# A change to a kernel

A Trainium2 kernel in raw Bass. Each change is traced through the code before it is run; then its result is given, and at the end why.

## The inputs

From the reference program:

~~~python
kernel_name = 'mk_flamingo_gated_d1_seqx_r4_226f30'
~~~

The reference program's inputs, by name, type and shape:

~~~text
x: float32 [4, 512, 256]
ctx_1024: float32 [4, 512, 256]
fside_BxSx3_0: float32 [4, 512, 3]
g_xattn: float32 [1]
g_ffn: float32 [1]
L0_xattn_Wq: float32 [256, 256]
L0_xattn_bq: float32 [256]
L0_xattn_Wk: float32 [256, 256]
L0_xattn_bk: float32 [256]
L0_xattn_Wv: float32 [256, 256]
L0_xattn_bv: float32 [256]
L0_xattn_Wo: float32 [256, 256]
L0_xattn_bo: float32 [256]
L0_xattn_dist_emb: float32 [33, 16]
L0_ffn_gate_w: float32 [16, 256]
L0_ffn_w1: float32 [16, 256, 128]
L0_ffn_w3: float32 [16, 256, 128]
L0_ffn_w2: float32 [16, 128, 256]
~~~

## The kernel

This version passes the check below. Parts that the changes do not touch are left out, as marked.

~~~python
from contextlib import ExitStack
import numpy as np
import concourse.bass as bass
from concourse import mybir
ALU = mybir.AluOpType
ACT = mybir.ActivationFunctionType
F32 = mybir.dt.float32
BF16 = mybir.dt.bfloat16
F16 = mybir.dt.float16
I32 = mybir.dt.int32
AX = mybir.AxisListType
RMAX = bass.bass_isa.ReduceOp.max
P = 128
B, S, D = 4, 512, 256
H, HD = 16, 16
NT = S // P
C = D // P
G = 4
NG = H // G
STEPS = B * NG
BINS = 32
FAR = 1e30
E, TOPK, INTER = 16, 4, 128
PARTS = 3
QPART = [0, 0, 1, 0, 2, 1]
KPART = [0, 1, 0, 2, 0, 1]
NPROD = len(QPART)
ROWS = NPROD * HD
NSLOT = 8
NROWS = ROWS + PARTS * NSLOT
KROWS = NROWS + PARTS
STACK_DMAS = 2 * NPROD + PARTS + 1
EPS = 1e-5
XS, WS = 64.0, 16.0
QSCALE = 1.0 / float(np.sqrt(HD))
NP_RING = 8
NE = G * NT
NM = 8
def step_units():
    order = []
    for i in range(NM // 2):
        order += [("e", 3 * i), ("e", 3 * i + 1), ("m", 2 * i), ("e", 3 * i + 2), ("m", 2 * i + 1)]
    return order + [("t", 0)] + [("e", e) for e in range(3 * NM // 2, NE)]
def extras(s):
    b, g = divmod(s, NG)
    if s == -1:
        return [("xT", 0), ("q", 0), ("k", 0), ("rk", 0), ("nr", 0)]
    out = []
    if g == 0:
        out.append(("v", b))
        if b >= 2:
            out.append(("sc", b - 2))
    if g == 1:
        if b + 1 < B:
            out.append(("xT", b + 1))
        if b >= 1:
            out.append(("wo", b - 1))
    if g == 2:
        if b + 1 < B:
            out.append(("rk", b + 1))
        if b >= 1:
            out.append(("nT", b - 1))
        if b + 1 < B:
            out += [("q", b + 1), ("k", b + 1), ("nr", b + 1)]
    if g == 3 and b >= 1:
        out.append(("lg", b - 1))
    return out
LATE = {0: [("sc", B - 2), ("wo", B - 1)], 2: [("nT", B - 1)], 3: [("lg", B - 1)], 6: [("sc", B - 1)]}
def ring_order():
    order = list(extras(-1)) + [("m", 0)] * NM + [("t", 0)]
    for s in range(STEPS):
        order += extras(s)
        if s + 1 < STEPS:
            order += [("m", s + 1)] * NM + [("t", s + 1)]
    for n in range(B * E):
        order += [("gu", n)] + LATE.get(n, [])
    return order
RING = {what: n for n, what in enumerate(ring_order())}
def bin_thresholds():
    def binned(d2):
        return np.float32(np.sqrt(d2)) / np.float32(5.0) * np.float32(BINS)
    out = np.zeros((1, BINS + 1), np.float32)
    for j in range(1, BINS + 1):
        t = np.float32((5.0 * j / BINS) ** 2)
        while binned(np.nextafter(t, np.float32(0))) >= j:
            t = np.nextafter(t, np.float32(0))
        while binned(t) < j:
            t = np.nextafter(t, np.float32(np.inf))
        out[0, j] = t
    return out
THRESHOLDS = bin_thresholds()
NEAR = float(THRESHOLDS[0, BINS])
def gated_block(nc, x, ctx_t, pos, pos_cols, g_x, g_f, wq, wk, bqk_cols, wv, bv, wo, bo, emb, emb_rows, gate_t,
                w1, w3, w2, nthr, slots, out_t):
    q_dram = nc.dram_tensor("q_parts", (C, PARTS, P, S), BF16, kind="Internal").ap()
    k_dram = nc.dram_tensor("k_parts", (C, PARTS, P, S), BF16, kind="Internal").ap()
    nq_dram = nc.dram_tensor("near_bias", (PARTS, P, S), BF16, kind="Internal").ap()
    nk_dram = nc.dram_tensor("near_keys", (P, S), BF16, kind="Internal").ap()
    sc_dram = nc.dram_tensor("scores", (E, B * S), F32, kind="Internal").ap()
    with ExitStack() as ctx:
        def sb(name, shape, dt=F32):
            return ctx.enter_context(nc.sbuf_tensor(name, shape, dt))
        def sem(name):
            return ctx.enter_context(nc.semaphore(name))
        W = [ctx.enter_context(nc.psum_tensor(f"W{i}", [P, 1024], F32)) for i in range(2)]
        SC = [ctx.enter_context(nc.psum_tensor(f"SC{i}", [P, S], F32)) for i in range(3)]
        O = ctx.enter_context(nc.psum_tensor("O", [P, S], F32))
        Y = [[SC[0], SC[1]], [SC[2], O]]
# ... lines 109 to 116 left out
        wq_sb, wk_sb, wv_sb = (sb(n, [P, C, D]) for n in ("wq_sb", "wk_sb", "wv_sb"))
# ... lines 118 to 129 left out
        before = sb("before", [P, P])
# ... lines 131 to 136 left out
        V = sb("V", [P, NT * H, 2 * HD])
        mneg = sb("mneg", [P, H, NT])
# ... lines 139 to 147 left out
        d2 = sb("d2", [P, 2, NT, S])
# ... lines 149 to 165 left out
        lg = sb("lg", [P, NT, E])
# ... lines 167 to 182 left out
        def w13(e):
            t = w13a[:, :] if e < 8 else w13b
            return t.rearrange("p (e l m i) -> p e l m i", e=8, l=2, m=4)[:, e % 8]
# ... lines 186 to 191 left out
        in_x = [sem(f"in_x{b}") for b in range(B)]
        stack_in = [sem(f"stack_in{c}") for c in range(C)]
        in_ctx, in_pos, in_qkw, in_bqk, in_vow = (sem(n) for n in "in_ctx in_pos in_qkw in_bqk in_vow".split())
# ... lines 195 to 197 left out
        w_full, w_free = sem("w_full"), sem("w_free")
        idents, wo_zero, ones_set, tabs_done, tg_done, npos_done = (
            sem(n) for n in "idents wo_zero ones_set tabs_done tg_done npos_done".split())
        veps_done, rstd_done, xn_done, yn_done, xb_done = (
            sem(n) for n in "veps_done rstd_done xn_done yn_done xb_done".split())
        qk_full, parts_done, v_done = (
            sem(n) for n in "qk_full parts_done v_done".split())
        parts_out = [sem(f"parts_out{i}") for i in range(2)]
        sq_done, d2_sum, d2_done, ext_done, extr_done, step_done = (
            sem(n) for n in "sq_done d2_sum d2_done ext_done extr_done step_done".split())
        m_done, m_split, m_in, qk_done, granted, exp_done, pv_done = (
            sem(n) for n in "m_done m_split m_in qk_done granted exp_done pv_done".split())
        oT_done, lg_done, lgexp_done, score_done, scT_done, sc_out = (
            sem(n) for n in "oT_done lg_done lgexp_done score_done scT_done sc_out".split())
        whi_done, wlo_done, silu_done, t1_done, act_done, w2_used = (
            sem(n) for n in "whi_done wlo_done silu_done t1_done act_done w2_used".split())
        near_tiles = sem("near_tiles")
        osb_done, out_done = sem("osb_done"), sem("out_done")
        nf_done, sel_done, rows_done, rows_out = (sem(n) for n in "nf_done sel_done rows_done rows_out".split())
        sq_neg = sem("sq_neg")
        dve_chain, pool_chain = sem("dve_chain"), sem("pool_chain")
        block = ctx.enter_context(nc.Block())
        EXPS = STEPS * NE
        def row(ap):
            return ap.rearrange("(o n) -> o n", o=1).broadcast_to([P, ap.shape[0]])
        @block.sync
        def _(sp):
            def load_x(b):
                sp.dma_start(x_sb[:, b * NT:(b + 1) * NT, :],
                             x[b].rearrange("(t p) d -> p t d", p=P)).then_inc(in_x[b], 16)
            def load_ctx(b):
                if b:
                    sp.wait_ge(w_full, RING["v", b - 1] + 1)
                sp.dma_start(cT[:, :, :], ctx_t[:, b * S:(b + 1) * S].rearrange("(c p) s -> p c s", p=P)
                             ).then_inc(in_ctx, 16)
            def load_pos(b):
                if b:
                    sp.wait_ge(sq_done, NT * b)
                sp.dma_start(pos_sb[:, :], pos[b:b + 1, :].broadcast_to([P, S * 3])).then_inc(in_pos, 16)
            def store_parts(b):
                if b:
                    sp.wait_ge(stack_in[1], 16 * STACK_DMAS * b)
                for i in range(2 * C):
                    n = 2 * C * b + i
                    sp.wait_ge(parts_done, n + 1)
                    sp.dma_start((k_dram if i >= C else q_dram)[i % C].rearrange("a p s -> p a s"),
                                 parts[:, n % 2, :, :]).then_inc(parts_out[n % 2], 16)
            def store_rows(b):
                sp.wait_ge(rows_done, b + 1)
                sp.dma_start(nk_dram, selT).then_inc(rows_out, 16)
                sp.dma_start(nq_dram.rearrange("a p s -> p a s"), nparts).then_inc(rows_out, 16)
            def load_stacks(b, c):
                for out in parts_out:
                    sp.wait_ge(out, 16 * C * (b + 1))
                if b:
                    sp.wait_ge(qk_done, NE * ((b - 1) * NG + 2 * c + 2))
                for stack, dram, order in ((Qst, q_dram, QPART), (Kst, k_dram, KPART)):
                    for g in range(NPROD):
# ... lines 256 to 268 left out
            def load_max_rows(s):
                g = s % NG
                sp.wait_ge(m_split, s + 1)
                for i in range(PARTS):
                    sp.dma_start(Qst[NROWS + i:NROWS + i + 1, G * g:G * g + G, :].rearrange(
                        "o h (t q) -> o (h t) q", q=P), mpart[:, g, i, :]).then_inc(m_in, 16)
            def store_scores(b):
                sp.wait_ge(scT_done, b + 1)
                sp.dma_start(sc_dram[:, b * S:(b + 1) * S], scT[:, :]).then_inc(sc_out, 16)
            load_x(0)
            load_ctx(0)
            for w, t in ((wq, wq_sb), (wk, wk_sb)):
                sp.dma_start(t[:, :, :], w.rearrange("(c p) n -> p c n", p=P)).then_inc(in_qkw, 16)
            load_pos(0)
            for b in range(1, B):
# ... lines 284 to 288 left out
            for s in range(-1, STEPS):
                b, g = divmod(s, NG)
                if s >= 0 and b + 1 < B:
                    if g == 1:
                        load_ctx(b + 1)
                        if b + 2 < B:
                            load_pos(b + 2)
                    if g == 2:
# ... lines 297 to 304 left out
            def load_expert(e):
                if e >= 2:
                    sp.wait_ge(wlo_done, e - 1)
                r = raw[:, e % 2, :]
                for i, w in enumerate((w1, w3)):
                    sp.dma_start(r[:, i * D:(i + 1) * D].rearrange("p (c i) -> p c i", c=C),
                                 w[e].rearrange("(c p) i -> p c i", p=P)).then_inc(in_raw[e % 2], 16)
                sp.dma_start(r[:, 2 * D:3 * D], w2[e]).then_inc(in_raw[e % 2], 16)
            def load_scores(n):
                b, e = divmod(n, E)
                if n == 0:
                    sp.wait_ge(qk_done, EXPS)
                if e == 0:
                    sp.wait_ge(sc_out, 16 * (b + 1))
                if n >= 3:
                    sp.wait_ge(t1_done, n - 2)
                sp.dma_start(sbc[:, n % 3, :], sc_dram[e:e + 1, b * S:(b + 1) * S].broadcast_to([P, S])
                             ).then_inc(in_scores[n % 3], 16)
            def store_out(b):
                sp.wait_ge(osb_done, b + 1)
                sp.dma_start(out_t[:, b * S:(b + 1) * S].rearrange("(c p) s -> p c s", p=P),
                             osb[:, :, :]).then_inc(out_done, 16)
# ... lines 327 to 341 left out
        def _(pool):
            links = [0]
            def link(ins):
                links[0] += 1
                ins.then_inc(pool_chain, 1)
                pool.wait_ge(pool_chain, links[0])
# ... lines 348 to 362 left out
            def power():
                powers[0] += 1
                pool.wait_ge(veps_done, powers[0])
                pool.tensor_tensor(rstd[:, :], veps[:, :], nhalf[:, :], ALU.pow).then_inc(rstd_done, 1)
            def split(n):
                pool.wait_ge(qk_full, n + 1)
                if n >= 2:
                    pool.wait_ge(parts_out[n % 2], 16 * (n // 2))
                h, m, l = (parts[:, n % 2, k, :] for k in range(PARTS))
                v = qk32[:, n % 2, :]
                link(pool.tensor_scalar(h, v, 1.0, 1.0, ALU.mult, ALU.mult))
                link(pool.tensor_tensor(v, v, h, ALU.subtract))
                link(pool.tensor_scalar(m, v, 1.0, 1.0, ALU.mult, ALU.mult))
                pool.tensor_tensor(l, v, m, ALU.subtract).then_inc(parts_done, 1)
            def distances(b):
                if b >= 2:
                    pool.wait_ge(step_done, (b - 1) * NG)
                for r in range(NT):
                    n = b * NT + r
                    pool.wait_ge(sq_done, n + 1)
                    o = d2[:, b % 2, r, :]
                    link(pool.tensor_tensor(o, sq[:, 0, :], sq[:, 1, :], ALU.add))
                    pool.tensor_tensor(o, sq[:, 2, :], o, ALU.subtract).then_inc(d2_sum, 1)
                    pool.wait_ge(d2_sum, n + 1)
                    own = o[:, r * P:(r + 1) * P]
                    pool.affine_select(out=own, in_=own, compare_op=ALU.not_equal, fill=-FAR, base=0,
                                       pattern=[[-1, P]], channel_multiplier=1).then_inc(d2_done, 1)
            def reduce_extremes(b):
                pool.wait_ge(ext_done, b + 1)
                pool.partition_all_reduce(extr[:, :], ext[:, :], P, RMAX).then_inc(extr_done, 1)
            def residual(b):
                pool.wait_ge(xn_done, b + 1)
                if b == 0:
                    pool.wait_ge(tabs_done, 1)
                xs = x_sb[:, b * NT:(b + 1) * NT, :]
                pool.tensor_tensor(xs, xs, bo_sb[:, None, :].broadcast_to([P, NT, D]), ALU.add).then_inc(xb_done, 1)
            power()
            distances(0)
            reduce_extremes(0)
            residual(0)
            for s in range(STEPS):
                b, g = divmod(s, NG)
                if g == 0 and b + 1 < B:
                    power()
                    distances(b + 1)
                    residual(b + 1)
                if g == 1:
                    if b >= 1:
                        power()
                    if b + 1 < B:
                        reduce_extremes(b + 1)
                if g == 2 and b + 1 < B:
                    for n in range(2 * C * (b + 1), 2 * C * (b + 2)):
                        split(n)
            for n in range(B * E):
                if n == 1:
                    power()
                pool.wait_ge(silu_done, n + 1)
                pool.wait_ge(in_scores[n % 3], 16 * (n // 3 + 1))
                if n >= 2:
                    pool.wait_ge(act_done, n - 1)
                pool.tensor_tensor(t1[:, n % 2, :], sg[:, n % 2, :], sbc[:, n % 3, :], ALU.mult).then_inc(t1_done, 1)
        @block.scalar
        def _(act):
            act.dma_start(npos[:, :, :], pos_cols).then_inc(in_small, 16)
            act.dma_start(bqk[:, :, :], bqk_cols).then_inc(in_bqk, 16)
            act.dma_start(tg[:, 0:1], row(g_x)).then_inc(in_gates, 16)
            act.dma_start(tg[:, 1:2], row(g_f)).then_inc(in_gates, 16)
# ... lines 431 to 448 left out
            def squares(n):
                act.wait_ge(in_pos, 16 * (n // NT + 1))
                if n:
                    act.wait_ge(d2_sum, n)
                v = pos_sb[:, :].rearrange("p (s a) -> p a s", a=3)
                for a in range(3):
                    ins = nc.scalar.activation(sq[:, a, :], v[:, a, :], ACT.Square, bias=npos[:, n, a:a + 1])
                ins.then_inc(sq_neg, 1)
                act.wait_ge(sq_neg, n + 1)
                nc.scalar.mul(sq[:, 2, :], sq[:, 2, :], -1.0).then_inc(sq_done, 1)
            def router_exp(b):
                act.wait_ge(lg_done, b + 1)
                nc.scalar.activation(pe[:, :, 0:E], lg[:, :, :], ACT.Exp, scale=1.0 / (XS * WS)).then_inc(lgexp_done, 1)
# ... lines 462 to 476 left out
            def split_high(e):
                act.wait_ge(in_raw[e % 2], 48 * (e // 2 + 1))
                if e == 0:
                    act.wait_ge(pv_done, STEPS * NT)
                if e == 8:
                    act.wait_ge(step_done, STEPS)
                nc.scalar.activation(w13(e)[:, 0, :, :], raw[:, e % 2, 0:2 * D].rearrange("p (m i) -> p m i", i=P),
                                     ACT.Copy, scale=WS)
                nc.scalar.activation(w2s[:, e, 0, :], raw[:, e % 2, 2 * D:3 * D], ACT.Copy, scale=WS).then_inc(whi_done, 1)
# ... lines 486 to 498 left out
        def _(dve):
            links, w, norms = [0], [0], [0]
            def link(ins):
                links[0] += 1
                ins.then_inc(dve_chain, 1)
                dve.wait_ge(dve_chain, links[0])
            def slot():
                dve.wait_ge(w_full, w[0] + 1)
                return W[w[0] % 2]
            def used(ins):
                w[0] += 1
                ins.then_inc(w_free, 1)
            def norm_stats(b):
                for t in range(NT):
                    ins = dve.bn_stats(st[:, t, :], x_sb[:, b * NT + t, :])
                link(ins)
                for t in range(NT):
                    ins = dve.bn_aggr(mv[:, t, :], st[:, t, :])
                link(ins)
                dve.tensor_scalar(veps[:, :], mv[:, :, 1], EPS, None, ALU.add).then_inc(veps_done, 1)
            def normalise(b, scale, done):
                norms[0] += 1
                dve.wait_ge(rstd_done, norms[0])
                if scale != 1.0:
                    link(dve.tensor_scalar(rstd[:, :], rstd[:, :], scale, None, ALU.mult))
                for t in range(NT):
                    ins = dve.tensor_scalar(xn[:, t, :], x_sb[:, b * NT + t, :], mv[:, t, 0:1], rstd[:, t:t + 1],
                                            ALU.subtract, ALU.mult)
                ins.then_inc(done, 1)
            def extremes(b):
                dve.wait_ge(d2_done, NT * (b + 1))
                if b:
                    dve.wait_ge(extr_done, b)
                for r in range(NT):
                    ins = dve.max(m8[:, r, :], d2[:, b % 2, r, :])
                link(ins)
                dve.tensor_scalar(nf[:, 0:NT], m8[:, :, 0], -NEAR, None, ALU.is_gt).then_inc(nf_done, 1)
                dve.tensor_reduce(ext[:, 0:1], m8[:, :, 0], AX.X, ALU.max)
                link(dve.scalar_tensor_tensor(out=near8[:, :, :], in0=m8[:, :, :], scalar=-NEAR, in1=m8[:, :, :],
                                              op0=ALU.is_gt, op1=ALU.mult))
                dve.tensor_reduce(ext[:, 1:2], near8[:, :, :], AX.XY, ALU.min, negate=True).then_inc(ext_done, 1)
            many = {}
            def choose_slots(b, t):
                link(dve.tensor_scalar(few[:, 0:1], t[:, NT:NT + 1], NSLOT + 0.5, None, ALU.is_lt))
                link(dve.tensor_scalar(few[:, 1:2], few[:, 0:1], 1.0, None, ALU.is_lt))
                dve.tensor_copy(flags[:, b, 0:1], few[:, 1:2])
                link(dve.tensor_scalar(nslot[:, :], nf[:, 0:NT], few[:, 0:1], None, ALU.mult))
                link(dve.scalar_tensor_tensor(out=nslot[:, :], in0=t[:, 0:NT], scalar=1.0, in1=nslot[:, :],
                                              op0=ALU.add, op1=ALU.mult))
                dve.tensor_tensor(sel.rearrange("p (t n) -> p t n", t=NT), nslot[:, :, None].broadcast_to([P, NT, P]),
                                  slot_of[:, None, :].broadcast_to([P, NT, P]), ALU.is_equal).then_inc(sel_done, 1)
            def near_rows(b, t):
# ... lines 551 to 562 left out
                with dve.If(any_ > 0):
# ... lines 564 to 573 left out
                    split_parts(nparts, brow)
                dve.drain().then_inc(rows_done, 1)
            def split_parts(out, v):
                for i in range(PARTS):
                    dve.tensor_copy(out[:, i, :], v)
                    dve.drain()
                    if i + 1 < PARTS:
                        dve.tensor_tensor(v, v, out[:, i, :], ALU.subtract)
                        dve.drain()
            def correct(tile, b, r, h):
                dist = d2[:, b % 2, bass.ds(r, 1), :].rearrange("p a q -> p (a q)")
                with dve.Fori(1, BINS + 1) as j:
                    dve.tensor_scalar(btmp, dist, nthr_sb[:, bass.ds(j, 1)], gtab[:, bass.ds(j * H + h, 1)],
                                      ALU.is_gt, ALU.mult)
                    dve.drain()
                    dve.tensor_tensor(tile, tile, btmp, ALU.add)
                    dve.drain()
            def row_max(s, qt, pair, tile):
                h = G * (s % NG) + 2 * pair
                out = mneg[:, h:h + 2, bass.ds(qt, 1)].rearrange("p h o -> p (h o)")
                return dve.tensor_reduce(out, tile[:, :].rearrange("p (h k) -> p h k", h=2), AX.X, ALU.max, negate=True)
            def exp_tile(s, e, bank):
                b, g = divmod(s, NG)
                dve.wait_ge(qk_done, e + (s * NE + 1))
                dve.sem_inc(near_tiles, 1)
                correct(SC[bank][:, :], b, e // G, e % G + G * g)
                dve.drain().then_inc(granted, 1)
            def max_slot(s, i, k, base):
                b, g = divmod(s, NG)
                dve.wait_ge(w_full, i * 2 + (base + k + 1))
                dve.sem_inc(near_tiles, 1)
                t = W[(base + k) % 2]
                with dve.If(many[b] > 0):
                    for h in range(2):
                        correct(t[:, h * S:(h + 1) * S], b, i, G * g + 2 * k + h)
                row_max(s, i, k, t)
                dve.drain().then_inc(w_free, 1)
            def grant(s):
                with dve.If(many[s // NG] < 1):
                    dve.sem_inc(granted, NE)
            def units(s):
                b, nb = max(s, 0) // NG, min(s + 1, STEPS - 1) // NG
                base = w[0]
                with dve.If(many[b] + many[nb] > 0):
                    with dve.Fori(0, NM // 2) as i:
                        for k in range(2):
                            if s >= 0:
                                with dve.If(many[b] > 0):
                                    for j in ((0, 1), (2,))[k]:
                                        exp_tile(s, i * 3 + j, (s * NE + j) % 3)
                            if s + 1 < STEPS:
                                max_slot(s + 1, i, k, base)
                with dve.Else():
                    for m in range(NM if s + 1 < STEPS else 0):
                        dve.wait_ge(w_full, base + m + 1)
                        row_max(s + 1, m // 2, m % 2, W[(base + m) % 2]).then_inc(w_free, 1)
                if s + 1 < STEPS:
                    w[0] = base + NM
                    dve.drain().then_inc(m_done, 1)
                    max_parts(s + 1)
                if s >= 0:
                    with dve.If(many[b] > 0):
                        for e in range(3 * NM // 2, NE):
                            exp_tile(s, e, (s * NE + e) % 3)
                if 0 <= s < STEPS - 1:
                    grant(s + 1)
                dve.drain().then_inc(step_done, 1)
            def max_parts(s):
                g = s % NG
                t = slot()[0:H, 0:P]
                link(dve.tensor_copy(mpart[:, g, 0, :], t))
                for i in range(1, PARTS):
                    link(dve.tensor_tensor(mtmp[:, :], t if i == 1 else mtmp[:, :], mpart[:, g, i - 1, :], ALU.subtract))
                    if i + 1 < PARTS:
                        link(dve.tensor_copy(mpart[:, g, i, :], mtmp[:, :]))
                dve.tensor_copy(mpart[:, g, PARTS - 1, :], mtmp[:, :]).then_inc(m_split, 1)
                w[0] += 1
                dve.drain().then_inc(w_free, 1)
            def norm_out(s):
                dve.wait_ge(pv_done, NT * (s + 1))
                q3 = rec[:, :].rearrange("p (q d) -> p q d", d=32)
                link(dve.transpose(rec[:, :], O[:, :]))
                link(dve.reciprocal(rs[:, :], q3[:, :, HD]))
                link(dve.tensor_tensor(q3, q3, rs[:, :, None].broadcast_to([P, S // 32, 32]), ALU.mult))
                dve.transpose(oT[:, s % NG, :], rec[:, :]).then_inc(oT_done, 1)
                dve.wait_ge(oT_done, s + 1)
            def router(b):
                def per_token(v):
                    return v[:, :, None].broadcast_to([P, NT, E])
# ... lines 663 to 680 left out
            def extra(kind, b):
# ... lines 682 to 686 left out
                if kind == "rk":
                    choose_slots(b, t)
                    w[0] += 1
                    dve.drain().then_inc(w_free, 1)
                elif kind == "nr":
                    near_rows(b, t)
                    w[0] += 1
                    dve.drain().then_inc(w_free, 1)
                elif kind == "xT":
                    used(dve.tensor_copy(xnT[:, :, :].rearrange("p c s -> p (c s)"), t[:, :]))
                elif kind == "q" or kind == "k":
                    i = "qk".index(kind)
                    for c in range(C):
                        n = 2 * C * b + C * i + c
                        if n >= 2:
                            dve.wait_ge(parts_done, n - 1)
                        ins = dve.tensor_scalar(qk32[:, n % 2, :], t[:, c * S:(c + 1) * S], bqk[:, i, c:c + 1],
                                                (QSCALE, 1.0)[i], ALU.add, ALU.mult).then_inc(qk_full, 1)
                        if b == 0:
                            if n >= 2:
                                dve.wait_ge(parts_out[n % 2], 16 * (n // 2))
                            dve.drain()
                            split_parts(parts[:, n % 2, :, :], qk32[:, n % 2, :])
                            dve.drain().then_inc(parts_done, 1)
                    w[0] += 1
                    dve.drain().then_inc(w_free, 1)
                elif kind == "v":
                    dve.wait_ge(pv_done, NT * NG * b) if b else dve.wait_ge(ones_set, 1)
                    used(dve.tensor_tensor(V[:, :, 0:HD].rearrange("p (t h) d -> p t h d", t=NT),
                                           t[:, :].rearrange("p (t h d) -> p t h d", t=NT, h=H),
# ... lines 717 to 753 left out
            dve.tensor_tensor(grow[:, 1:], erow[:, 0:BINS], erow[:, 1:BINS + 1], ALU.subtract)
            dve.tensor_scalar(bo_sb[:, :], bo_sb[:, :], tg[:, 0:1], None, ALU.mult).then_inc(tabs_done, 1)
            normalise(0, 1.0, xn_done)
            for h in range(H):
# ... lines 758 to 763 left out
            dve.scalar_tensor_tensor(out=gate_h[:, 1, :, :], in0=gate_sb[:, :, :], scalar=WS, in1=gate_h[:, 0, :, :],
                                     op0=ALU.mult, op1=ALU.subtract).then_inc(tabs_done, 1)
            dve.wait_ge(in_bqk, 16)
            for kind, b in extras(-1):
                if kind == "rk":
                    extremes(0)
                extra(kind, b)
            grant(0)
            units(-1)
            dve.wait_ge(in_vow, 16 * 6)
            for s in range(STEPS):
                b, g = divmod(s, NG)
                for kind, eb in extras(s):
                    extra(kind, eb)
                if s >= 1:
                    norm_out(s - 1)
                if b + 1 < B:
                    if g == 0:
                        dve.wait_ge(in_x[b + 1], 16)
                        norm_stats(b + 1)
                    if g == 1:
                        extremes(b + 1)
                units(s)
                if g == 0 and b + 1 < B:
                    normalise(b + 1, 1.0, xn_done)
                if g == 1 and b >= 1:
                    normalise(b - 1, XS, yn_done)
            def split_low(e):
                dve.wait_ge(whi_done, e + 1)
                r = raw[:, e % 2, :]
                dve.scalar_tensor_tensor(out=w13(e)[:, 1, :, :].rearrange("p m i -> p (m i)"), in0=r[:, 0:2 * D], scalar=WS,
                                         in1=w13(e)[:, 0, :, :].rearrange("p m i -> p (m i)"), op0=ALU.mult, op1=ALU.subtract)
                dve.scalar_tensor_tensor(out=w2s[:, e, 1, :], in0=r[:, 2 * D:3 * D], scalar=WS, in1=w2s[:, e, 0, :],
                                         op0=ALU.mult, op1=ALU.subtract).then_inc(wlo_done, 1)
            def result(b):
                dve.wait_ge(w2_used, E * (b + 1))
                if b:
                    dve.wait_ge(out_done, 16 * b)
                for c in range(C):
                    ins = dve.tensor_scalar(osb[:, c, :], Y[b % 2][c][:, :], 1.0 / WS, None, ALU.mult)
                ins.then_inc(osb_done, 1)
# ... lines 805 to 827 left out
        def _(pe_):
            mm, w, o_n = nc.tensor.matmul, [0], [0]
            def slot():
                if w[0] >= 2:
                    pe_.wait_ge(w_free, w[0] - 1)
                return W[w[0] % 2]
            def full(ins):
                w[0] += 1
                ins.then_inc(w_full, 1)
            def transposes(t):
                for c in range(C):
                    for k in range(NT):
                        ins = nc.tensor.transpose(t[:, c * S + k * P:c * S + (k + 1) * P], xn[:, k, c * P:(c + 1) * P],
                                                  ident[:, :])
                full(ins)
            def extra(kind, b):
                if kind == "xT":
                    pe_.wait_ge(xn_done, b + 1)
                elif kind == "q":
                    pe_.wait_ge(w_free, RING["xT", b] + 1)
                    if b == 0:
                        pe_.wait_ge(in_qkw, 32)
                elif kind == "k":
                    pe_.wait_ge(in_ctx, 16 * (b + 1))
                elif kind == "v" and b == 0:
                    pe_.wait_ge(in_vow, 16 * 6)
                elif kind == "wo":
                    pe_.wait_ge(oT_done, NG * (b + 1))
                elif kind == "nT":
                    pe_.wait_ge(yn_done, b + 1)
                elif kind == "lg":
                    pe_.wait_ge(w_free, RING["nT", b] + 1)
                    pe_.wait_ge(tabs_done, 2)
                elif kind == "sc":
                    pe_.wait_ge(score_done, b + 1)
                elif kind == "rk":
                    pe_.wait_ge(nf_done, b + 1)
                elif kind == "nr":
                    pe_.wait_ge(sel_done, b + 1)
# ... lines 867 to 912 left out
            def exp_scores(s, e):
                b, g = divmod(s, NG)
                n, r, h = s * NE + e, e // G, G * g + e % G
                if e == 0:
                    pe_.wait_ge(m_in, 16 * PARTS * (s + 1))
                if n >= 3:
                    pe_.wait_ge(exp_done, n - 2)
                mm(SC[n % 3][:, :], Kst[0:KROWS, h, r * P:(r + 1) * P], Qst[0:KROWS, h, :], start=True, stop=False,
                   skip_group_check=True)
                for i in range(2):
                    ins = mm(SC[n % 3][:, r * P:(r + 1) * P], ident_h[:, :], diag[:, i, h, :], start=False,
                             stop=(i == 1), skip_group_check=True)
                ins.then_inc(qk_done, 1)
            def max_scores(s, m):
                b, g = divmod(s, NG)
                r = m // 2
                if m == 0 and g % 2 == 0:
                    pe_.wait_ge(stack_in[g // 2], 16 * STACK_DMAS * (b + 1))
                t = slot()
                for i in range(2):
                    h = G * g + 2 * (m % 2) + i
                    mm(t[:, i * S:(i + 1) * S], Qst[0:NROWS, h, r * P:(r + 1) * P], Kst[0:NROWS, h, :],
                       start=True, stop=False, skip_group_check=True)
                    ins = mm(t[:, i * S + r * P:i * S + (r + 1) * P], ident_h[:, :], diag[:, 0, h, :],
                             start=False, stop=True, skip_group_check=True)
                full(ins)
            def max_transpose(s):
                pe_.wait_ge(m_done, s + 1)
                g = s % NG
                full(nc.tensor.transpose(slot()[0:H, 0:P], mneg[:, G * g:G * g + G, :].rearrange("p h t -> p (h t)"),
                                         ident[:, :]))
            def values(s, r):
                b, g = divmod(s, NG)
                if r == 0:
                    if s:
                        pe_.wait_ge(oT_done, s)
                    if g == 0:
                        pe_.wait_ge(w_free, RING["v", b] + 1)
                pe_.wait_ge(exp_done, s * NE + (r + 1) * G)
                for j in range(G):
                    n = s * NE + r * G + j
                    ins = mm(O[32 * j:32 * j + 32, :], V[:, r * H + G * g + j, :], pr[:, n % NP_RING, :],
                             start=(r == 0), stop=(r == NT - 1), skip_group_check=True)
                ins.then_inc(pv_done, 1)
            pe_.wait_ge(idents, 1)
            for kind, b in extras(-1):
                extra(kind, b)
            pe_.wait_ge(tabs_done, 2)
            pe_.wait_ge(ones_set, 1)
            for s in range(-1, STEPS):
                late = s >= 1
                if s >= 0:
                    for kind, b in extras(s):
                        extra(kind, b)
                        if late:
                            values(s - 1, NT - 1)
                            late = False
                for kind, i in step_units():
                    if kind == "e" and s >= 0:
                        exp_scores(s, i)
                        if i == 1 and late:
                            values(s - 1, NT - 1)
                        if i % G == 1 and i > G:
                            values(s, i // G - 1)
                    if kind == "m" and s + 1 < STEPS:
                        max_scores(s + 1, i)
                    if kind == "t" and s + 1 < STEPS:
                        max_transpose(s + 1)
            def gate_up(n):
                b, e = divmod(n, E)
                if b == 0:
                    pe_.wait_ge(wlo_done, e + 1)
                if e == 0:
                    pe_.wait_ge(w_free, RING["nT", b] + 1)
                t = slot()
                for m in range(2):
                    pairs = [(c, i, j) for c in range(C) for i, j in ((0, 0), (0, 1), (1, 0))]
                    for k, (c, i, j) in enumerate(pairs):
                        ins = mm(t[:, m * S:(m + 1) * S], w13(e)[:, i, C * m + c, :], x2T[:, j, c, b * S:(b + 1) * S],
                                 start=(k == 0), stop=(k == len(pairs) - 1))
                full(ins)
# ... lines 994 to 1022 left out
def kernel(**inputs):
# ... lines 1024 to 1027 left out
    given = {
# ... lines 1029 to 1031 left out
        "pos_cols": pos_.reshape(B * NT, P, 3).transpose(1, 0, 2),
        "g_x": a["g_xattn"], "g_f": a["g_ffn"],
        "wq": a["L0_xattn_Wq"], "wk": a["L0_xattn_Wk"],
        "bqk_cols": np.stack([a["L0_xattn_bq"].reshape(C, P), a["L0_xattn_bk"].reshape(C, P)]).transpose(2, 0, 1),
        "wv": a["L0_xattn_Wv"], "bv": a["L0_xattn_bv"], "wo": a["L0_xattn_Wo"], "bo": a["L0_xattn_bo"],
        "emb": a["L0_xattn_dist_emb"], "emb_rows": np.tile(a["L0_xattn_dist_emb"].T, (NSLOT, 1)), "gate_t": a["L0_ffn_gate_w"].T,
        "w1": a["L0_ffn_w1"], "w3": a["L0_ffn_w3"], "w2": a["L0_ffn_w2"], "nthr": -THRESHOLDS,
# ... lines 1039 to 1042 left out
    for name, v in given.items():
        v = np.ascontiguousarray(v)
        arrays[f"in_{name}"] = v
        args[name] = nc.dram_tensor(f"in_{name}", v.shape, mybir.dt.from_np(v.dtype), kind="ExternalInput").ap()
    args["out_t"] = nc.dram_tensor("out_t", (D, B * S), F32, kind="ExternalOutput").ap()
# ... lines 1048 to 1051 left out
~~~

## The check

Each version is built for the chip and then run in the instruction-level simulator with its race detector on. The run must end, and the outputs must be finite and agree with the reference within bounds. A version can fail by a data race, a semaphore race, a deadlock, NaN or inf, wrong values, a read of memory that it has not written, or a refusal by the build. The simulator fills memory that was never written with NaN and refuses most reads of bytes that still belong to an earlier tile.

## Change 1, to the kernel above

~~~diff
--- before.py
+++ after.py
@@ -36,42 +36,29 @@
 NP_RING = 8
 NE = G * NT
 NM = 8
-def step_units():
+def step_units(s):
     order = []
     for i in range(NM // 2):
-        order += [("e", 3 * i), ("e", 3 * i + 1), ("m", 2 * i), ("e", 3 * i + 2), ("m", 2 * i + 1)]
-    return order + [("t", 0)] + [("e", e) for e in range(3 * NM // 2, NE)]
-def extras(s):
+        order += [("x", i), ("m", 2 * i), ("e", 2 * i), ("m", 2 * i + 1), ("e", 2 * i + 1)]
+    order += [("t", 0), ("x", NM // 2)] + [("e", e) for e in range(NM, NE)]
+    drop = "e" if s < 0 else "m t" if s == STEPS - 1 else ""
+    return [u for u in order if u[0] not in drop.split()]
+def extras(s, place):
     b, g = divmod(s, NG)
     if s == -1:
-        return [("xT", 0), ("q", 0), ("k", 0), ("rk", 0), ("nr", 0)]
-    out = []
-    if g == 0:
-        out.append(("v", b))
-        if b >= 2:
-            out.append(("sc", b - 2))
-    if g == 1:
-        if b + 1 < B:
-            out.append(("xT", b + 1))
-        if b >= 1:
-            out.append(("wo", b - 1))
-    if g == 2:
-        if b + 1 < B:
-            out.append(("rk", b + 1))
-        if b >= 1:
-            out.append(("nT", b - 1))
-        if b + 1 < B:
-            out += [("q", b + 1), ("k", b + 1), ("nr", b + 1)]
-    if g == 3 and b >= 1:
-        out.append(("lg", b - 1))
-    return out
+        return {0: [("k", 0), ("xT", 0), ("q", 0), ("rk", 0), ("nr", 0)]}.get(place, [])
+    prev, nxt = b >= 1, b + 1 < B
+    return [(kind, c) for where, at, kind, c, there in (
+        (0, 0, "v", b, True), (0, 1, "sc", b - 2, b >= 2), (0, 2, "wo", b - 1, prev),
+        (1, 0, "k", b + 1, nxt), (1, 2, "xT", b + 1, nxt), (1, 3, "rk", b + 1, nxt), (1, 4, "nr", b + 1, nxt),
+        (2, 0, "q", b + 1, nxt), (2, 1, "nT", b - 1, prev), (3, 1, "lg", b - 1, prev),
+    ) if (where, at) == (g, place) and there]
 LATE = {0: [("sc", B - 2), ("wo", B - 1)], 2: [("nT", B - 1)], 3: [("lg", B - 1)], 6: [("sc", B - 1)]}
 def ring_order():
-    order = list(extras(-1)) + [("m", 0)] * NM + [("t", 0)]
-    for s in range(STEPS):
-        order += extras(s)
-        if s + 1 < STEPS:
-            order += [("m", s + 1)] * NM + [("t", s + 1)]
+    order = []
+    for s in range(-1, STEPS):
+        for kind, i in step_units(s):
+            order += extras(s, i) if kind == "x" else [(kind, s + 1)] if kind in "mt" else []
     for n in range(B * E):
         order += [("gu", n)] + LATE.get(n, [])
     return order
@@ -200,8 +187,7 @@
             sem(n) for n in "idents wo_zero ones_set tabs_done tg_done npos_done".split())
         veps_done, rstd_done, xn_done, yn_done, xb_done = (
             sem(n) for n in "veps_done rstd_done xn_done yn_done xb_done".split())
-        qk_full, parts_done, v_done = (
-            sem(n) for n in "qk_full parts_done v_done".split())
+        qk_full, parts_done = (sem(n) for n in "qk_full parts_done".split())
         parts_out = [sem(f"parts_out{i}") for i in range(2)]
         sq_done, d2_sum, d2_done, ext_done, extr_done, step_done = (
             sem(n) for n in "sq_done d2_sum d2_done ext_done extr_done step_done".split())
@@ -211,7 +197,6 @@
             sem(n) for n in "oT_done lg_done lgexp_done score_done scT_done sc_out".split())
         whi_done, wlo_done, silu_done, t1_done, act_done, w2_used = (
             sem(n) for n in "whi_done wlo_done silu_done t1_done act_done w2_used".split())
-        near_tiles = sem("near_tiles")
         osb_done, out_done = sem("osb_done"), sem("out_done")
         nf_done, sel_done, rows_done, rows_out = (sem(n) for n in "nf_done sel_done rows_done rows_out".split())
         sq_neg = sem("sq_neg")
@@ -240,7 +225,7 @@
                 for i in range(2 * C):
                     n = 2 * C * b + i
                     sp.wait_ge(parts_done, n + 1)
-                    sp.dma_start((k_dram if i >= C else q_dram)[i % C].rearrange("a p s -> p a s"),
+                    sp.dma_start((q_dram if i >= C else k_dram)[i % C].rearrange("a p s -> p a s"),
                                  parts[:, n % 2, :, :]).then_inc(parts_out[n % 2], 16)
             def store_rows(b):
                 sp.wait_ge(rows_done, b + 1)
@@ -275,9 +260,9 @@
             def store_scores(b):
                 sp.wait_ge(scT_done, b + 1)
                 sp.dma_start(sc_dram[:, b * S:(b + 1) * S], scT[:, :]).then_inc(sc_out, 16)
+            load_ctx(0)
             load_x(0)
-            load_ctx(0)
-            for w, t in ((wq, wq_sb), (wk, wk_sb)):
+            for w, t in ((wk, wk_sb), (wq, wq_sb)):
                 sp.dma_start(t[:, :, :], w.rearrange("(c p) n -> p c n", p=P)).then_inc(in_qkw, 16)
             load_pos(0)
             for b in range(1, B):
@@ -289,8 +274,9 @@
             for s in range(-1, STEPS):
                 b, g = divmod(s, NG)
                 if s >= 0 and b + 1 < B:
+                    if g == 0:
+                        load_ctx(b + 1)
                     if g == 1:
-                        load_ctx(b + 1)
                         if b + 2 < B:
                             load_pos(b + 2)
                     if g == 2:
@@ -406,14 +392,13 @@
                     power()
                     distances(b + 1)
                     residual(b + 1)
-                if g == 1:
-                    if b >= 1:
-                        power()
-                    if b + 1 < B:
+                if g == 0 and b >= 1:
+                    power()
+                if g in (1, 2) and b + 1 < B:
+                    for n in range(2 * C * (b + 1) + C * (g - 1), 2 * C * (b + 1) + C * g):
+                        split(n)
+                    if g == 1:
                         reduce_extremes(b + 1)
-                if g == 2 and b + 1 < B:
-                    for n in range(2 * C * (b + 1), 2 * C * (b + 2)):
-                        split(n)
             for n in range(B * E):
                 if n == 1:
                     power()
@@ -581,7 +566,7 @@
                         dve.tensor_tensor(v, v, out[:, i, :], ALU.subtract)
                         dve.drain()
             def correct(tile, b, r, h):
-                dist = d2[:, b % 2, bass.ds(r, 1), :].rearrange("p a q -> p (a q)")
+                dist = d2[:, b % 2, r, :]
                 with dve.Fori(1, BINS + 1) as j:
                     dve.tensor_scalar(btmp, dist, nthr_sb[:, bass.ds(j, 1)], gtab[:, bass.ds(j * H + h, 1)],
                                       ALU.is_gt, ALU.mult)
@@ -590,54 +575,73 @@
                     dve.drain()
             def row_max(s, qt, pair, tile):
                 h = G * (s % NG) + 2 * pair
-                out = mneg[:, h:h + 2, bass.ds(qt, 1)].rearrange("p h o -> p (h o)")
-                return dve.tensor_reduce(out, tile[:, :].rearrange("p (h k) -> p h k", h=2), AX.X, ALU.max, negate=True)
-            def exp_tile(s, e, bank):
+                return dve.tensor_reduce(mneg[:, h:h + 2, qt], tile[:, :].rearrange("p (h k) -> p h k", h=2), AX.X, ALU.max, negate=True)
+            def exp_tile(s, e):
                 b, g = divmod(s, NG)
-                dve.wait_ge(qk_done, e + (s * NE + 1))
-                dve.sem_inc(near_tiles, 1)
-                correct(SC[bank][:, :], b, e // G, e % G + G * g)
+                n = s * NE + e
+                dve.wait_ge(qk_done, n + 1)
+                correct(SC[n % 3][:, :], b, e // G, e % G + G * g)
                 dve.drain().then_inc(granted, 1)
-            def max_slot(s, i, k, base):
+            def max_slot(s, m, near):
                 b, g = divmod(s, NG)
-                dve.wait_ge(w_full, i * 2 + (base + k + 1))
-                dve.sem_inc(near_tiles, 1)
-                t = W[(base + k) % 2]
-                with dve.If(many[b] > 0):
-                    for h in range(2):
-                        correct(t[:, h * S:(h + 1) * S], b, i, G * g + 2 * k + h)
-                row_max(s, i, k, t)
-                dve.drain().then_inc(w_free, 1)
+                t = slot()
+                if near:
+                    with dve.If(many[b] > 0):
+                        for h in range(2):
+                            correct(t[:, h * S:(h + 1) * S], b, m // 2, G * g + 2 * (m % 2) + h)
+                used(row_max(s, m // 2, m % 2, t))
             def grant(s):
                 with dve.If(many[s // NG] < 1):
                     dve.sem_inc(granted, NE)
+            def tiles(s, near):
+                for kind, i in step_units(s):
+                    if kind == "x" and 0 < i < NM // 2:
+                        for what, b in extras(s, i):
+                            extra(what, b)
+                        between(s, i)
+                    if kind == "m":
+                        max_slot(s + 1, i, near)
+                    if kind == "e" and near and i < NM:
+                        with dve.If(many[s // NG] > 0):
+                            exp_tile(s, i)
             def units(s):
                 b, nb = max(s, 0) // NG, min(s + 1, STEPS - 1) // NG
-                base = w[0]
+                start = w[0], links[0], norms[0]
                 with dve.If(many[b] + many[nb] > 0):
-                    with dve.Fori(0, NM // 2) as i:
-                        for k in range(2):
-                            if s >= 0:
-                                with dve.If(many[b] > 0):
-                                    for j in ((0, 1), (2,))[k]:
-                                        exp_tile(s, i * 3 + j, (s * NE + j) % 3)
-                            if s + 1 < STEPS:
-                                max_slot(s + 1, i, k, base)
+                    tiles(s, True)
+                after = w[0], links[0], norms[0]
+                w[0], links[0], norms[0] = start
                 with dve.Else():
-                    for m in range(NM if s + 1 < STEPS else 0):
-                        dve.wait_ge(w_full, base + m + 1)
-                        row_max(s + 1, m // 2, m % 2, W[(base + m) % 2]).then_inc(w_free, 1)
+                    tiles(s, False)
+                assert after == (w[0], links[0], norms[0])
                 if s + 1 < STEPS:
-                    w[0] = base + NM
                     dve.drain().then_inc(m_done, 1)
                     max_parts(s + 1)
                 if s >= 0:
+                    for what, c in extras(s, NM // 2):
+                        extra(what, c)
                     with dve.If(many[b] > 0):
-                        for e in range(3 * NM // 2, NE):
-                            exp_tile(s, e, (s * NE + e) % 3)
+                        for e in range(NM, NE):
+                            exp_tile(s, e)
                 if 0 <= s < STEPS - 1:
                     grant(s + 1)
                 dve.drain().then_inc(step_done, 1)
+            def between(s, place):
+                b, g = divmod(s, NG)
+                if s < 0:
+                    return
+                if place == 0 and g == 0 and b + 1 < B:
+                    dve.wait_ge(in_x[b + 1], 16)
+                    norm_stats(b + 1)
+                if place == 1:
+                    if g == 0 and b + 1 < B:
+                        normalise(b + 1, 1.0, xn_done)
+                    if s >= 1:
+                        norm_out(s - 1)
+                    if g == 1 and b + 1 < B:
+                        extremes(b + 1)
+                if place == 3 and g == 1 and b >= 1:
+                    normalise(b - 1, XS, yn_done)
             def max_parts(s):
                 g = s % NG
                 t = slot()[0:H, 0:P]
@@ -695,13 +699,13 @@
                 elif kind == "xT":
                     used(dve.tensor_copy(xnT[:, :, :].rearrange("p c s -> p (c s)"), t[:, :]))
                 elif kind == "q" or kind == "k":
-                    i = "qk".index(kind)
+                    i = "kq".index(kind)
                     for c in range(C):
                         n = 2 * C * b + C * i + c
                         if n >= 2:
                             dve.wait_ge(parts_done, n - 1)
                         ins = dve.tensor_scalar(qk32[:, n % 2, :], t[:, c * S:(c + 1) * S], bqk[:, i, c:c + 1],
-                                                (QSCALE, 1.0)[i], ALU.add, ALU.mult).then_inc(qk_full, 1)
+                                                (1.0, QSCALE)[i], ALU.add, ALU.mult).then_inc(qk_full, 1)
                         if b == 0:
                             if n >= 2:
                                 dve.wait_ge(parts_out[n % 2], 16 * (n // 2))
@@ -764,7 +768,9 @@
             dve.scalar_tensor_tensor(out=gate_h[:, 1, :, :], in0=gate_sb[:, :, :], scalar=WS, in1=gate_h[:, 0, :, :],
                                      op0=ALU.mult, op1=ALU.subtract).then_inc(tabs_done, 1)
             dve.wait_ge(in_bqk, 16)
-            for kind, b in extras(-1):
+            for kind, b in extras(-1, 0):
+                if kind == "xT":
+                    dve.wait_ge(xn_done, 1)
                 if kind == "rk":
                     extremes(0)
                 extra(kind, b)
@@ -772,22 +778,10 @@
             units(-1)
             dve.wait_ge(in_vow, 16 * 6)
             for s in range(STEPS):
-                b, g = divmod(s, NG)
-                for kind, eb in extras(s):
-                    extra(kind, eb)
-                if s >= 1:
-                    norm_out(s - 1)
-                if b + 1 < B:
-                    if g == 0:
-                        dve.wait_ge(in_x[b + 1], 16)
-                        norm_stats(b + 1)
-                    if g == 1:
-                        extremes(b + 1)
+                for kind, b in extras(s, 0):
+                    extra(kind, b)
+                between(s, 0)
                 units(s)
-                if g == 0 and b + 1 < B:
-                    normalise(b + 1, 1.0, xn_done)
-                if g == 1 and b >= 1:
-                    normalise(b - 1, XS, yn_done)
             def split_low(e):
                 dve.wait_ge(whi_done, e + 1)
                 r = raw[:, e % 2, :]
@@ -845,10 +839,10 @@
                     pe_.wait_ge(xn_done, b + 1)
                 elif kind == "q":
                     pe_.wait_ge(w_free, RING["xT", b] + 1)
+                elif kind == "k":
+                    pe_.wait_ge(in_ctx, 16 * (b + 1))
                     if b == 0:
                         pe_.wait_ge(in_qkw, 32)
-                elif kind == "k":
-                    pe_.wait_ge(in_ctx, 16 * (b + 1))
                 elif kind == "v" and b == 0:
                     pe_.wait_ge(in_vow, 16 * 6)
                 elif kind == "wo":
@@ -955,28 +949,28 @@
                              start=(r == 0), stop=(r == NT - 1), skip_group_check=True)
                 ins.then_inc(pv_done, 1)
             pe_.wait_ge(idents, 1)
-            for kind, b in extras(-1):
-                extra(kind, b)
-            pe_.wait_ge(tabs_done, 2)
-            pe_.wait_ge(ones_set, 1)
             for s in range(-1, STEPS):
                 late = s >= 1
-                if s >= 0:
-                    for kind, b in extras(s):
-                        extra(kind, b)
-                        if late:
-                            values(s - 1, NT - 1)
-                            late = False
-                for kind, i in step_units():
-                    if kind == "e" and s >= 0:
+                for kind, i in step_units(s):
+                    if kind == "x":
+                        for what, b in extras(s, i):
+                            extra(what, b)
+                            if late:
+                                values(s - 1, NT - 1)
+                                late = False
+                        if s == -1 and i == 0:
+                            pe_.wait_ge(tabs_done, 2)
+                            pe_.wait_ge(ones_set, 1)
+                    if kind == "e":
                         exp_scores(s, i)
                         if i == 1 and late:
                             values(s - 1, NT - 1)
+                            late = False
                         if i % G == 1 and i > G:
                             values(s, i // G - 1)
-                    if kind == "m" and s + 1 < STEPS:
+                    if kind == "m":
                         max_scores(s + 1, i)
-                    if kind == "t" and s + 1 < STEPS:
+                    if kind == "t":
                         max_transpose(s + 1)
             def gate_up(n):
                 b, e = divmod(n, E)
@@ -1032,7 +1026,7 @@
         "pos_cols": pos_.reshape(B * NT, P, 3).transpose(1, 0, 2),
         "g_x": a["g_xattn"], "g_f": a["g_ffn"],
         "wq": a["L0_xattn_Wq"], "wk": a["L0_xattn_Wk"],
-        "bqk_cols": np.stack([a["L0_xattn_bq"].reshape(C, P), a["L0_xattn_bk"].reshape(C, P)]).transpose(2, 0, 1),
+        "bqk_cols": np.stack([a["L0_xattn_bk"].reshape(C, P), a["L0_xattn_bq"].reshape(C, P)]).transpose(2, 0, 1),
         "wv": a["L0_xattn_Wv"], "bv": a["L0_xattn_bv"], "wo": a["L0_xattn_Wo"], "bo": a["L0_xattn_bo"],
         "emb": a["L0_xattn_dist_emb"], "emb_rows": np.tile(a["L0_xattn_dist_emb"].T, (NSLOT, 1)), "gate_t": a["L0_ffn_gate_w"].T,
         "w1": a["L0_ffn_w1"], "w3": a["L0_ffn_w3"], "w2": a["L0_ffn_w2"], "nthr": -THRESHOLDS,
~~~

### Trace

1. The hunks, in order.
- `step_units(s)`, `extras(s, place)`, `ring_order`: the W ring order is rebuilt, with extras at places 0 to 4 inside a step.
- Semaphores `v_done` and `near_tiles` go.
- SP: `store_parts` puts k first; `load_ctx(0)` and wk load first; `load_ctx(b+1)` moves from g=1 to g=0.
- Pool: the second `power()` moves to g=0; the splits are halved over g=1 and g=2.
- DVE: dynamic loops become Python loops; `tiles` is emitted in both `If` and `Else`; `between` takes norm_stats, normalise, norm_out and extremes; the order becomes "kq".
- PE: the `in_qkw` wait moves to k; the loop follows `step_units(s)`.
- Host: `bqk_cols` stacks bk first.

2. Ring order. For s=0 `step_units` gives x0 m0 e0 m1 e1 x1 m2 e2 m3 e3 x2 m4 e4 m5 e5 x3 m6 e6 m7 e7 t x4 e8..e15. s=-1 drops e, and s=15 drops m and t but keeps x. The PE walks that list. The DVE walks place 0 before `units`, then places 1 to 3 and the m units in `tiles`, then `max_parts` (t), then place 4. Slot order is identical on both engines, and `ring_order` uses the same list. `kind in "mt"` admits only m and t, x having been taken already. This closes.

3. Are the Python counters right after two traced branches? `start = w[0], links[0], norms[0]` is restored before `Else`, and the assert compares the ends. `correct` uses drains, not `link`, so both branches make the same number of links. Extras are traced twice, but `many[b]` must come from `nr`, which sits at place 4, outside both branches (`0 < i < NM // 2`). `choose_slots` at place 3 only writes tensors.

4. The k/q swap. For b=0, n=0,1 are k and n=2,3 are q. `store_parts` sends i<C to `k_dram`; the bias index is 0 for k and `bqk_cols` has bk first; the scale is (1.0, QSCALE). All four changes agree. PE k waits `in_ctx` 16 and `in_qkw` 32, so q, later on the same queue, has both weights. q still waits `w_free` for xT. The matmul lines of `extra` are left out, but they choose operands by kind.

5. Split flow for b=1. k at (1,0) writes n=4 and n=5 after `parts_done` 3 and 4. Pool `split(4)` needs `qk_full` 5 and `parts_out[0]` at 32, which stores n=0 and n=2 give. q at (2,0), n=6, waits `parts_done` 5, meaning split(4) is done. split(6) waits `parts_out[0]` at 48, from store n=4, for which SP waits only on `parts_done` 5. Pool's ranges are 4..5 at g=1 and 6..7 at g=2. No circle among the printed waits.

6. Does moving `load_ctx` overwrite cT early? It waits `w_full` at RING["v", b]+1, after v's matmuls; k of b is earlier in the queue. The next reader, k of b+1 at (1,0), waits `in_ctx` 16*(b+2). cT is safe. SP cannot block there, since v is at place 0 and PE issues it before any `m_in` wait of that step.

7. xn, mv and rstd. At s=4 (b=1): norm_stats(2) at place 0, first power, normalise(2) at place 1, wo(0) at place 2, second power, and normalise(0) at (1,3) of s=5. Pool's order is power, distances(2), residual(2), power, matching DVE. xT(2) at (1,2) is consumed by DVE before normalise(0) rewrites xn at place 3. nT(0) at (2,1) reads xn after `yn_done`. At b=3 only the wo power remains. Whether wo makes the second veps lies in left-out lines.

8. Could distances(2) overwrite d2 half 0 while step 3 still corrects from it? `step_done` ≥ 4 is met after units(2), since units(-1) counts too. But the preceding `power()` needs the `veps_done` of norm_stats(2), which DVE issues in `between(4, 0)` after units(3), whose exp tiles end in drains. For distances(3), norm_stats(3) follows units(7) likewise. Safe.

9. O and oT. DVE's norm_out(s-1) at place 1 waits pv_done NT*s. PE gives values(s-1,3) after the first extra of place 0, or after e1, which precedes x1. For g=3 place 0 is empty, so e1 serves, and `late = False` prevents a second issue at lg. values(s,0) follows e5 and waits `oT_done` s. wo at (0,2) follows norm_out of place 1 and needs NG*b, exactly that count. The next norm_out writes oT only after DVE has consumed wo. Ordered.

10. Deadlock through the near path. For s=3: PE e0 and e1 need exp_done 46 and 47, both belonging to step 2, which DVE granted in full in units(2). values(2,3) needs 48, also step 2. DVE goes m0 e0 m1 e1, then lg. Does a left-out ACT router wait block? Formerly lg came before every near grant of step 3; lg needs none of that step's exps now. A router wait inside step 2's last exps would matter, but those lines are left out. The same argument covers extremes at (1,1): squares had to precede step 1's exps.

11. PE rk at (1,3) waits `nf_done`, incremented at (1,1); nr at (1,4) waits `sel_done` from rk. reduce_extremes follows splits 4 and 5, whose inputs exist from (1,0). sc at (0,1) waits the score of batch b-2. store_scores on SP is left out in position. Non-near: `grant(s+1)` gives 16 at the end of units(s), unchanged.

12. PSUM and last-tile handling. In max_slot, `used(row_max)` frees W on the reduction's own completion, the form the old `Else` had; `correct` drains first. m_done follows a drain. The Trainium skill says a DVE drain does not order a same-engine read after a write without a semaphore, but that concerns the automatic flush; here `dve.drain()` is an explicit instruction. `mneg[:, h:h+2, qt]` is a legal two-element output. Exp tiles 0..7 go in `tiles`, 8..15 after; each grants once, so 16 per step. n%3 picks the bank PE wrote.

13. Stack loads. c=0 of batch b+1 still waits `qk_done` through step g=1 and `parts_out` through q's stores. max_scores for the next batch starts in step g=3, after q at (2,0). The last step has no m, no place-0 extra at g=3, and lg(2) at place 1. Counts hold.

14. Weighing. No printed line yields a fault. The riskiest new access is the xn rewrite by normalise(b-1) inside step g=1, closed by DVE's wait on xT's `w_full` one place earlier. The remaining risk is a deadlock from unseen ACT or SP ordering. The forecast is a pass.

Verdict before the run: it passes the check (chance of passing: 77 in 100).

### Result

The version passed the check.

## Why change 1 passed

A near version failed with a data race:

~~~text
PsumBankConflict: PSUM bank conflict (core 0): DVE READ(O) and the earlier PE WRITE(O) both use PSUM bank 7, partitions 0-31, and nothing orders them: the earlier instruction is PE instruction #878 and engine DVE is only synchronized with PE instructions through #877.
Prior Instruction I-19929 :  PE Matmult wait:S[exp_done]>=112 out=[dt.float32@O_set:[[512, 32], [1, 512]]] in=[dt.float32@pr_set+2048:[[4096, 128], [1, 512]], dt.float32@V_set+1792:[[2048, 128], [1, 32]]] start_tensor_calc=False stop_tensor_calc=True tile_size=(128, 32) tile_position=(0, 0) 
[cut]
~~~

From that version to this one:

~~~diff
--- before.py
+++ after.py
@@ -188,6 +188,5 @@
         veps_done, rstd_done, xn_done, yn_done, xb_done = (
             sem(n) for n in "veps_done rstd_done xn_done yn_done xb_done".split())
-        qk_full, parts_done, v_done = (
-            sem(n) for n in "qk_full parts_done v_done".split())
+        qk_full, parts_done = (sem(n) for n in "qk_full parts_done".split())
         parts_out = [sem(f"parts_out{i}") for i in range(2)]
         sq_done, d2_sum, d2_done, ext_done, extr_done, step_done = (
@@ -199,5 +198,4 @@
         whi_done, wlo_done, silu_done, t1_done, act_done, w2_used = (
             sem(n) for n in "whi_done wlo_done silu_done t1_done act_done w2_used".split())
-        near_tiles = sem("near_tiles")
         osb_done, out_done = sem("osb_done"), sem("out_done")
         nf_done, sel_done, rows_done, rows_out = (sem(n) for n in "nf_done sel_done rows_done rows_out".split())
@@ -609,9 +607,9 @@
             def units(s):
                 b, nb = max(s, 0) // NG, min(s + 1, STEPS - 1) // NG
-                before_ = w[0], links[0], norms[0]
+                start = w[0], links[0], norms[0]
                 with dve.If(many[b] + many[nb] > 0):
                     tiles(s, True)
                 after = w[0], links[0], norms[0]
-                w[0], links[0], norms[0] = before_
+                w[0], links[0], norms[0] = start
                 with dve.Else():
                     tiles(s, False)
@@ -968,4 +966,5 @@
                         if i == 1 and late:
                             values(s - 1, NT - 1)
+                            late = False
                         if i % G == 1 and i > G:
                             values(s, i // G - 1)
~~~

The easiest place to break is the deferred `values(s - 1, NT - 1)`, which writes bank O. Extras now interleave with the units: the PE order is x0 m0 e0 m1 e1 x1. At g=3 place 0 is empty, so e1 issues the call. From s=7 on, place 1 then holds `lg`, whose loop again asks `if late:`. The `late = False` after the e1 call keeps it to one issue.

The near version lacks that line. Its message names `exp_done>=112`: s*16+16=112 gives `values(6, 3)`, issued in step 7, the first step with an empty place 0 and an extra at place 1. DVE's `norm_out(6)` waits `pv_done` 28, which the first issue already meets. The second issue, PE #878, is therefore unordered with DVE's read of O. Likely #877 is the last `lg` matmul, which DVE had awaited through `w_full`.

By the same trace s=11, 14 and 15 would also repeat the call (14 because q is gone at b=3 and `nT` sits at place 1); not run past the first conflict.

The old kernel had no second chance: all extras preceded the units. The deciding rule is from the code: the wait counts one issue per step. The Trainium skill says two engines in one bank and quadrant at once collide, so order is required.

On a chip. No chip run of this version is shown, and a pass in the simulator leaves that open.

The trace in hindsight. The forecast was right. Step 9 decided it: it names `late = False` as what "prevents a second issue at lg", which is what the near version lacks. It mentions only g=3; at s=14 the `nT` extra poses the same question.

Step 10 is false: for s=3 it says DVE goes "m0 e0 m1 e1, then lg". At s=3 b=0, so `lg` is not there; it first appears at s=7. Step 5 is false where it says that for store n=4 SP waits "only on `parts_done` 5": n=4 is the first store of `store_parts(1)`, which before it also waits `stack_in[1]` at 16*STACK_DMAS, the stack loads of batch 0.

Step 14 calls the xn rewrite the riskiest access; no run tests that ranking. Steps 3 (where `many[b]` is set), 4 (`extra` operands), 7 (second veps), 10 (the router and ScalarE order) and 11 (position of `store_scores`) rested on left-out lines. The pass settles the deadlock doubt in the simulator for the check's inputs.

To carry over. When extras move from before a step's units to between them, check every once-per-step flag at each place that tests it: each issue must clear it, or a deferred PSUM write is issued again after the reader's count is already met.
